# A change to a kernel

A Trainium2 kernel in Tile. Each change is traced through the code before it is run; then its result is given, and at the end why.

## The inputs

From the reference program:

~~~python
kernel_name = 'mk_conv_attn_hybrid_d4_conv_nchw96_8ba86c'
~~~

The reference program's inputs, by name, type and shape:

~~~text
x: float32 [4, 96, 64, 64]
L0_conv_ln_g: float32 [2, 96]
L0_conv_ln_b: float32 [2, 96]
L0_conv_in_w: float32 [2, 96, 384]
L0_conv_conv_w: float32 [2, 192, 4]
L0_conv_conv_b: float32 [2, 192]
L0_conv_xproj_w: float32 [2, 192, 38]
L0_conv_dt_w: float32 [2, 6, 192]
L0_conv_dt_b: float32 [2, 192]
L0_conv_A_log: float32 [2, 192, 16]
L0_conv_Dp: float32 [2, 192]
L0_conv_out_w: float32 [2, 192, 96]
L0_conv_gp_w: float32 [96, 96]
L0_conv_gp_b: float32 [96]
L0_conv_fus_w: float32 [96, 192]
L0_conv_fus_b: float32 [96]
L0_conv_bn_g: float32 [96]
L0_conv_bn_b: float32 [96]
L1_conv_conv_w: float32 [96, 1, 7, 7]
L1_conv_conv_b: float32 [96]
L1_conv_ln_g: float32 [96]
L1_conv_ln_b: float32 [96]
L1_conv_w1: float32 [96, 384]
L1_conv_b1: float32 [384]
L1_conv_w2: float32 [384, 96]
L1_conv_b2: float32 [96]
L1_conv_layer_scale: float32 [96, 1, 1]
L2_attn_Wqkv: float32 [96, 288]
L2_attn_bqkv: float32 [288]
L2_attn_Wff: float32 [96, 96]
L2_attn_bff: float32 [96]
L2_ffn_W1: float32 [384, 96]
L2_ffn_b1: float32 [384]
L2_ffn_W2: float32 [96, 384]
L2_ffn_b2: float32 [96]
L3_attn_w1: float32 [192, 96]
L3_attn_bn1_gamma: float32 [192]
L3_attn_bn1_beta: float32 [192]
L3_attn_bn1_mean: float32 [192]
L3_attn_bn1_var: float32 [192]
L3_attn_r: float32 [192, 192]
L3_attn_i: float32 [192, 192]
L3_attn_rb: float32 [192]
L3_attn_ib: float32 [192]
L3_attn_w2: float32 [96, 192]
L3_attn_bn2_gamma: float32 [96]
L3_attn_bn2_beta: float32 [96]
L3_attn_bn2_mean: float32 [96]
L3_attn_bn2_var: float32 [96]
L3_ffn_W1: float32 [384, 96]
L3_ffn_b1: float32 [384]
L3_ffn_W2: float32 [96, 384]
L3_ffn_b2: float32 [96]
~~~

## The kernel

This version passes the check below. Parts that the changes do not touch are left out, as marked.

~~~python
from contextlib import ExitStack
import numpy as np
import concourse.bass as bass
import concourse.tile as tile
from concourse import mybir
from concourse.masks import make_identity
F32 = mybir.dt.float32
F16 = mybir.dt.float16
F8 = mybir.dt.float8e5
BF16 = mybir.dt.bfloat16
AF = mybir.ActivationFunctionType
ALU = mybir.AluOpType
PSUM = bass.MemoryType.PSUM
DRAM = bass.MemoryType.DRAM
B, C, HW, L = 4, 96, 64, 4096
NT = B * L
T = 1024
NSC = L // T
MB = 512
EPS = 1e-5
DIN, NST, DTR = 192, 16, 6
HID = 384
# ... lines 23 to 26 left out
for _name, _w in (
    [(f"{k}{i}", w) for i in range(2) for k, w in (("ln_g", 1), ("ln_b", 1))]
    + [("gp_b", 1), ("fus_b", 1), ("bn_g", 1), ("bn_b", 1)]
    + [("c_b", 1), ("c_ln_g", 1), ("c_ln_b", 1), ("c_b2", 1), ("c_ls", 1)]
    + [("bff", 1), ("f2_b2", 1), ("f3_b2", 1), ("g2", 1), ("be2", 1), ("m2", 1), ("v2", 1)]
):
    V96[_name] = (_n, _w)
    _n += _w
# ... lines 35 to 41 stand in the diff
class Net:
    def __init__(self, tc, ins, out):
        self.tc, self.nc, self.ins, self.out = tc, tc.nc, ins, out
    def v(self, name, j=0, w=1):
        a = V96[name][0] + j
        return self.vec[:, a : a + w]
    def v128(self, name, j=0, w=1):
        a = V128[name][0] + j
        return self.vec128[:, a : a + w]
    def rsqrt(self, pool, src, name):
        nc = self.nc
        p, n = src.shape
# ... lines 54 to 57 left out
    def consts(self, ctx):
        tc, nc, ins = self.tc, self.nc, self.ins
        pool = ctx.enter_context(tc.tile_pool(name="const", bufs=1))
# ... lines 61 to 69 left out
        self.ident = pool.tile([128, 128], F32, name="ident")
        make_identity(nc, self.ident)
        self.center = pool.tile([C, C], F32, name="center")
        nc.vector.tensor_scalar_add(self.center, self.ident[:C, :C], -1.0 / C)
        self.stats = pool.tile([C, NT // MB, 6], F32, name="stats")
        self.osc = pool.tile([C, 1], F32, name="osc")
        self.osh = pool.tile([C, 1], F32, name="osh")
    def layer0(self, dram, scratch):
        tc, nc, ins = self.tc, self.nc, self.ins
        x_in = ins["x"]
        with ExitStack() as ctx:
# ... lines 81 to 87 stand in the diff
                t = pool.tile(shape, dtype, name=name)
                nc.sync.dma_start(t, ins[name])
                return t
            def small(rows, cols):
                return psum.tile([128, MB], F32, name="w_ps", tag="ps")[:rows, :cols]
            w_x = cp.tile([C + 1, 2, 4, DIN], F32, name="w_x")
# ... lines 94 to 107 stand in the diff
            fbias = cp.tile([C, B], F32, name="fbias")
            pooled = cp.tile([C, B * NSC], F32, name="pooled")
            with tc.tile_pool(name="l0s", bufs=1) as wk:
                in_w = load(wk, "in_w", [C, 2, HID])
                nc.scalar.activation(nega, self.v128("A", 0, 48), AF.Exp)
                nc.vector.tensor_scalar_mul(nega, nega, -1.0)
                row = load(wk, "conv_rows", [1, 2 * 4 * DIN])
                one = wk.tile([1, C + 1], F32, name="one")
                nc.vector.memset(one, 1.0)
                rows = wk.tile([C + 1, 2 * 4 * DIN], F32, name="conv_taps")
                for a in range(0, 2 * 4 * DIN, MB):
                    ps = small(C + 1, MB)
                    nc.tensor.matmul(ps, one, row[:, a : a + MB], start=True, stop=True)
                    nc.scalar.copy(rows[:, a : a + MB], ps)
                rows = rows.rearrange("p (i k d) -> p i k d", i=2, k=4)
                bias = wk.tile([C + 1, 2, DIN], F32, name="conv_bias")
                nc.sync.dma_start(bias[C:], ins["conv_bias"])
                aug = wk.tile([C, C + 1], F32, name="aug")
                for i in range(2):
                    nc.vector.tensor_scalar_mul(aug[:, :C], self.ident[:C, :C], self.v(f"ln_g{i}"))
                    nc.vector.tensor_copy(aug[:, C:], self.v(f"ln_b{i}"))
                    ps = small(C + 1, HID)
                    nc.tensor.matmul(ps, aug, in_w[:, i], start=True, stop=True)
                    for k in range(4):
# ... lines 132 to 146 stand in the diff
            n = cp.tile([C + 1, T + 3], F32, name="n")
            nc.vector.memset(n[C:], 1.0)
            dbl = cp.tile([97 + DTR, T], F32, name="dbl")
            nc.vector.memset(dbl[C:], 1.0)
            r3s = [cp.tile([C, T], BF16, name=f"r3{k}") for k in range(2)]
            for r3 in r3s:
                nc.vector.memset(r3, 0.0)
            xd = dram.tile([C, B, T], F32, name="xd")
            halves = [slice(a, a + MB) for a in range(0, T, MB)]
            AHEAD = 3
            def tile_ps(rows=C):
                return psum.tile([128, MB], F32, name="ps", tag="ps")[:rows]
            def mm(ps, w, rhs, start=True, stop=True, shift=0, **kw):
# ... lines 160 to 190 stand in the diff
                for b in range(B):
                    for s in range(NSC):
                        xt = wk.tile([128, T + 1], F32, name="gp_x", tag="hs", bufs=9)[:C, :T]
                        nc.sync.dma_start(xt, x_in[b, :, s * T : (s + 1) * T])
                        k = b * NSC + s
                        nc.vector.reduce_sum(pooled[:, k : k + 1], xt, axis=mybir.AxisListType.X)
                    yield
                pool4 = cp.tile([C, B], F32, name="pool4")
# ... lines 199 to 201 left out
                gp = cp.tile([C, B], F32, name="gp")
# ... lines 203 to 205 left out
                nc.tensor.matmul(ps, fus[:, 1, :], gp, start=True, stop=True)
# ... lines 207 to 212 left out
            def first_stage(k):
                b, s, i = items[k]
                m = made[k]
                steps = {}
                def at_slot(t):
                    def keep(f):
                        steps.setdefault(t - 24, []).append(f)
                    return keep
                @at_slot(-10)
# ... lines 222 to 227 left out
                @at_slot(-6)
                def _():
                    m["ps"] = [tile_ps(), tile_ps()]
                    for at, ps in zip(halves, m["ps"]):
                        nc.tensor.matmul(ps, self.center, m["xn"][:, at], start=True, stop=True)
                @at_slot(-5)
                def _():
                    m["sq"] = wk.tile([C, T], F32, name="sq", tag="sq")
                    for at, ps in zip(halves, m["ps"]):
                        nc.scalar.activation(m["sq"][:, at], ps, AF.Square)
                        nc.scalar.copy(n[:C, 3 + at.start : 3 + at.stop], ps)
                @at_slot(-4)
                def _():
                    m["ps"] = [tile_ps(), tile_ps()]
                    for at, ps in zip(halves, m["ps"]):
                        nc.tensor.matmul(ps, self.ones, m["sq"][:, at], start=True, stop=True)
                @at_slot(-3)
# ... lines 245 to 247 left out
                        nc.scalar.activation(ps, ps, AF.Exp, scale=-0.5)
                @at_slot(-2)
                def _():
                    for at, ps in zip(halves, m["ps"]):
                        x = n[:C, 3 + at.start : 3 + at.stop]
# ... lines 253 to 287 stand in the diff
                        nc.scalar.copy(dbl[:nb, at], ps[:nb])
                    cd = m["cd"] = dram.tile([2 * NST, T], F32, name="cd", tag="cd", bufs=2)
                    nc.sync.dma_start(cd, dbl[: 2 * NST])
                def less(r):
                    for at, ps in zip(halves, m["ps"]):
                        nc.tensor.matmul(ps[:C], part[:, r], r3[:, at], start=False, stop=True, skip_group_check=True)
                def next_part(r):
                    rows = slice(32 * r + 32, 32 * r + 64)
# ... lines 296 to 350 stand in the diff
                for s4 in range(4):
                    nc.sync.dma_start(
                        t[32 * s4 : 32 * s4 + 32], made["cd"][row + s4 : row + s4 + 1].to_broadcast([32, T])
# ... lines 354 to 380 stand in the diff
                mm(x, sel_b[:, order[t][1], :], made[k]["r3"])
                u = psum_x.tile([128, T], F32, name="u", tag="xu")
                return x, u
            def exp(m):
                k, t = divmod(m, NTL)
                h, g, j = order[t]
                col = items[k][2] * 24 + column(t)
# ... lines 388 to 391 left out
                made[k]["da", t] = da
                nc.scalar.activation(da, made[k]["dd", h, j], AF.Exp, scale=nega[:, col : col + 1])
            def times_b(m):
                k, t = divmod(m, NTL)
                h, g, j = order[t]
                u = made[k]["u", t] = wk.tile([128, T], F32, name="up", tag="up", bufs=2)
                nc.gpsimd.tensor_mul(u, made[k]["ud", h, j], made[k]["brep", g])
            def scan(m, x, u):
                k, t = divmod(m, NTL)
                b, s, i = items[k]
                h, g, j = order[t]
                if on_pool(m):
                    u = made[k].pop(("u", t))
                else:
                    nc.vector.tensor_mul(u, made[k]["ud", h, j], x)
                hs = made[k]["hs", t] = wk.tile([128, T + 1], F32, name="hs", tag="hs", bufs=9)
                col = column(t)
                st = state[:, b, i, col : col + 1]
                nc.vector.tensor_tensor_scan(hs[:, 1:], made[k].pop(("da", t)), u, 0.0 if s == 0 else st, ALU.mult, ALU.add)
            def times_c(m):
                k, t = divmod(m, NTL)
                hs = made[k]["hs", t]
                nc.gpsimd.tensor_mul(hs[:, :T], hs[:, 1:], made[k]["crep", order[t][1]])
            def keep_state(m):
                k, t = divmod(m, NTL)
                b, s, i = items[k]
# ... lines 418 to 456 stand in the diff
                        nc.scalar.activation(o[:, at], ps, AF.Identity, bias=fbias[:, b : b + 1])
# ... lines 458 to 481 stand in the diff
                    if 1 <= m <= last:
# ... lines 483 to 512 stand in the diff
            r = self.rsqrt(cp, mv[:, 1:2], "bn_r")
            nc.vector.tensor_mul(self.osc, r, self.v("bn_g"))
            nc.vector.tensor_mul(r, mv[:, 0:1], self.osc)
            nc.vector.tensor_sub(self.osh, self.v("bn_b"), r)
    def consts2(self, wk, small):
        tc, nc, ins = self.tc, self.nc, self.ins
        pool = self.pool2
        def load(name, shape, dtype=F32):
            t = pool.tile(shape, dtype, name=name)
            nc.sync.dma_start(t, ins[name])
            return t
        self.c_w1 = load("c_w1", [C, HID])
        self.c_w2 = load("c_w2", [128, 3, C])
        self.c_b1 = pool.tile([128, 3], F32, name="c_b1s")
        ps = small(128, 4)
# ... lines 528 to 531 left out
        nc.vector.tensor_add(self.c_b1, self.v128("c_b1", 0, 3), ps[:, :3])
# ... lines 533 to 539 left out
        self.wkv = load("wkv", [C + 1, 2 * C])
        self.wqt = load("wqt", [C, C + 1])
        self.wff = load("wff", [C, C])
        self.mask = load("mask", [C, C])
        self.ffn = {}
        for k in ("f2", "f3"):
            a = wk.tile([C, HID], F32, name="w1raw", tag="raww1")
            nc.sync.dma_start(a, ins[f"{k}_w1"])
            w1 = pool.tile([C, HID], F8, name=f"{k}w1q")
            nc.vector.tensor_copy(w1, a, saturate=False)
# ... lines 550 to 555 left out
            for b, src in ((b1, self.v128(f"{k}_b1", 0, 3)), (b2, self.v(f"{k}_b2"))):
                q = wk.tile(list(b.shape), F8, name="bq", tag=f"bq{b.shape[0]}{k}")
                nc.vector.tensor_copy(q, src, saturate=False)
                nc.vector.tensor_copy(b, q)
            self.ffn[k] = (w1, w2, b1, b2)
        self.a_w1 = load("a_w1", [C + 1, NF])
        rows = wk.tile([C + 1, 4, NF], F32, name="bn1_rows")
        nc.sync.dma_start(rows, ins["bn1_rows"].partition_broadcast(C + 1))
        s1 = wk.tile([C + 1, NF], F32, name="bn1_s")
        nc.scalar.activation(s1, rows[:, 3, :], AF.Sqrt, bias=self.eps[: C + 1])
        nc.vector.reciprocal(s1, s1)
        nc.vector.tensor_mul(s1, s1, rows[:, 0, :])
        nc.vector.tensor_mul(self.a_w1[:C], self.a_w1[:C], s1[:C])
        shift = wk.tile([C + 1, NF], F32, name="bn1_b")
        nc.vector.tensor_mul(shift, s1, rows[:, 2, :])
        nc.vector.tensor_sub(self.a_w1[C:], rows[C:, 1, :], shift[C:])
# ... lines 572 to 580 left out
        nc.vector.tensor_scalar_mul(gain, self.ident[:C, :C], self.s2)
# ... lines 582 to 586 left out
        self.dft1 = load("dft1", [N1, 2 * 65])
        self.twid = load("twid", [128, 2, 2 * 65])
        self.dft2 = load("dft2", [128, 3 * 128])
        self.dft64 = load("dft64", [128, 2, 128])
    def layer1(self, scratch, t):
# ... lines 592 to 595 left out
        with ExitStack() as ctx:
            xpool = ctx.enter_context(tc.tile_pool(name="l1x", bufs=1))
            xt = xpool.tile([128, C, B, NR + 4], F32, name="xt")
            cb = xpool.tile([C, 1], F32, name="cb")
            with (
                tc.manual_schedule(engines=engines),
                tc.tile_pool(name="l1a", bufs=1) as wk,
                tc.tile_pool(name="l1ap", bufs=1, space=PSUM) as psum,
            ):
                for at in (slice(0, 2), slice(NR + 2, NR + 4)):
                    nc.gpsimd.memset(xt[:, :, :, at], 0.0)
                def tokens(b, s):
                    at = slice(b * L + s * T, b * L + (s + 1) * T)
# ... lines 609 to 614 left out
                def turn(b, s):
                    for h in range(2):
                        ps = psum.tile([128, 4, C], F32, name="xt_ps", tag="xt", bufs=4)
                        for d in range(4):
                            a = b * L + s * T + (4 * h + d) * 128
                            nc.tensor.matmul(ps[:, d], t[:, a : a + 128], self.ident[:C, :C], start=True, stop=True)
# ... lines 621 to 624 left out
                        else:
                            nc.scalar.copy(dst, ps)
                chunks = [(b, s) for b in range(B) for s in range(NSC)]
                tokens(*chunks[0])
                for k, chunk in enumerate(chunks):
                    if k + 1 < len(chunks):
                        tokens(*chunks[k + 1])
# ... lines 632 to 635 left out
                def load(g):
                    w = wk.tile([128, GC, 4, 128], F32, name="band", tag="band", bufs=3)
                    nc.sync.dma_start(w, ins["band"][g])
                    return w
                def outer(g):
                    x2 = wk.tile([128, 2 * GC, B, NR], F32, name="x2", tag="x2", bufs=3)
                    at = slice(g * 2 * GC, (g + 1) * 2 * GC)
# ... lines 643 to 645 left out
                def small(rows, cols):
                    ps = psum.tile([128, 4, C], F32, name="w_ps", tag="xt", bufs=4)
                    return ps.rearrange("p a c -> p (a c)")[:rows, :cols]
                x2 = [outer(0)]
                for g in range(C // GC):
                    if g == 8:
                        self.consts2(wk, small)
                    if g % 2 == 0 and g + 2 < C // GC:
                        x2.append(outer(g // 2 + 1))
                    w = load(g)
                    ps = psum.tile([128, GC, B, NR], F32, name="cv_ps", tag="cv", bufs=4)
                    for d in range(GC):
                        c = g * GC + d
                        for k, j in enumerate((1, 0, 2)):
# ... lines 660 to 666 left out
                    else:
                        nc.scalar.copy(dst, ps)
            wk = ctx.enter_context(tc.tile_pool(name="l1w", bufs=1))
            psum = ctx.enter_context(tc.tile_pool(name="l1p", bufs=1, space=PSUM))
            acc, sq, xc, g = {}, {}, {}, {}
            def back(i):
                ps = psum.tile([C, 4, 128], F32, name="tp_ps", tag="tp")
                b, r = divmod(4 * i, NR)
                for d in range(4):
                    nc.tensor.matmul(ps[:, d], xt[:, :, b, 2 + r + d], self.ident, start=True, stop=True)
                acc[i] = wk.tile([C, MB], F32, name="acc", tag="acc", bufs=5)
                nc.vector.tensor_copy(acc[i], ps.rearrange("p r n -> p (r n)"))
            def centered(i):
# ... lines 680 to 683 left out
                xc[i] = wk.tile([C, MB], F32, name="xc", tag="xc", bufs=9)
                nc.vector.tensor_scalar_add(xc[i], ps, cb)
            def normed(i):
# ... lines 687 to 691 left out
                nc.gpsimd.tensor_mul(xc[i], xc[i], rs)
            def hidden(i):
                g[i] = wk.tile([128, 3, MB], F32, name="g", tag="g", bufs=3)
                n = xc.pop(i)
                for m in range(3):
                    ps = psum.tile([128, MB], F32, name="g_ps", tag="g", bufs=4)
                    nc.tensor.matmul(ps, self.c_w1[:, m * 128 : (m + 1) * 128], n, start=True, stop=True)
                    nc.scalar.activation(g[i][:, m, :], ps, AF.Gelu, bias=self.c_b1[:, m : m + 1])
            def out(i):
                ps = psum.tile([C, MB], F32, name="m_ps", tag="m")
                for m in range(3):
                    nc.tensor.matmul(ps, self.c_w2[:, m, :], g[i][:, m, :], start=m == 0, stop=m == 2)
                g.pop(i)
                td = t[:, i * MB : (i + 1) * MB]
                nc.vector.scalar_tensor_tensor(td, ps, self.c_b2, td, ALU.add, ALU.add)
# ... lines 707 to 727 left out
    def norm_steps(self, t, wk, psum):
        nc = self.nc
        xc, sq, rs = {}, {}, {}
        def center(i):
            a = i * MB % NT
            xc[i] = psum.tile([C, MB], F32, name="xc_ps", tag="xc", bufs=3)
# ... lines 734 to 745 left out
    def layer2(self, t, h3):
# ... lines 747 to 750 left out
        with ExitStack() as ctx:
            wk = ctx.enter_context(tc.tile_pool(name="l2w", bufs=1))
            psum = ctx.enter_context(tc.tile_pool(name="l2p", bufs=1, space=PSUM))
# ... lines 754 to 758 left out
            hs = []
# ... lines 760 to 808 left out
            def out(i):
                ps = psum.tile([C, MB], F32, name="o_ps", tag="o")
                nc.tensor.matmul(ps, g[i // NB], block(i), start=True, stop=True)
                td = t[:, i * MB : (i + 1) * MB]
                nc.vector.scalar_tensor_tensor(td, ps, self.v("bff"), td, ALU.add, ALU.add)
# ... lines 814 to 846 left out
    def ffn_steps(self, k, t, wk, psum, tags, out=None):
        nc = self.nc
        w1, w2, b1, b2 = self.ffn[k]
# ... lines 850 to 879 left out
    def qffn(self, t, k, out):
# ... lines 881 to 883 left out
        with ExitStack() as ctx:
            wk = ctx.enter_context(tc.tile_pool(name=f"{k}w", bufs=2))
            psum = ctx.enter_context(tc.tile_pool(name=f"{k}p", bufs=1, space=PSUM))
# ... lines 887 to 901 left out
    def fourier(self, dram, t, h):
# ... lines 903 to 906 left out
        its = [(u, g) for u in range(len(units)) for g in range(0, CG, G)]
        with ExitStack() as ctx:
# ... lines 909 to 914 left out
            def misc(rows):
                return pln.tile([128, MB], F32, name="m_ps", tag="m", bufs=2)[:rows]
# ... lines 917 to 930 left out
            def norm(b):
# ... lines 932 to 934 left out
                order = steps[:1]
                for one, two in zip(steps[1:], steps2):
                    order += [one, two]
                return order + steps2[-1:]
            def w1(b, n):
# ... lines 940 to 951 left out
            def over_n1(i):
# ... lines 953 to 958 left out
                for k in range(2):
# ... lines 960 to 965 left out
                    pp.append(p)
# ... lines 967 to 969 left out
            def over_n2(i):
# ... lines 971 to 980 left out
                coef = self.v128("id", 0, 96).rearrange("p (k g) -> p k g", k=2)[:, :, cg : cg + G]
# ... lines 982 to 987 left out
                for d in range(G):
                    at = slice(d * K1, (d + 1) * K1)
                    for k, (w, bias) in enumerate((("rd", "rb"), ("id", "ib"))):
                        nc.scalar.activation(
                            v[:, k, d], xr[:, at], AF.Identity, scale=self.v128(w, cg + d), bias=self.v128(bias, cg + d)
# ... lines 993 to 995 left out
            def fold(i):
# ... lines 997 to 1002 left out
                for k, (one, two, op) in enumerate(((0, 2, ALU.add), (3, 1, ALU.subtract))):
# ... lines 1004 to 1010 left out
            def over_k2(i):
# ... lines 1012 to 1015 left out
                for e in range(0, G, 3):
# ... lines 1017 to 1021 left out
                    nc.scalar.copy(
# ... lines 1023 to 1025 left out
            def row64(u):
# ... lines 1027 to 1030 left out
                nc.scalar.copy(r, ps.rearrange("p (n c) -> p n c", c=4))
                d = dram.tile([1, N2 * C], F32, name="d64", tag="d64", bufs=2)
                nc.sync.dma_start(d.rearrange("o (n g c) -> g (o n) c", n=N2, c=4), r)
                nc.sync.dma_start(bt[u][64:65].rearrange("p n c -> p (n c)"), d)
            def over_k1(u, n, kept):
# ... lines 1036 to 1041 left out
                nc.scalar.copy(kept[u, n], ps.rearrange("p n a -> p (n a)"))
# ... lines 1043 to 1053 left out
            with tc.manual_schedule(engines=engines):
                for n in range(0, N2, 2):
                    w1(0, n)
                kept = {}
                for j in range(len(its) + 12):
                    main, fill = [], []
                    ub, k = divmod(j - 2 * PER, PER)
                    if j < len(its):
                        main.append(lambda j=j: over_n1(j))
                    blocks = [(ub, n) for n in (8 * k, 8 * k + 4)] if 0 <= ub < len(units) else []
                    if 2 <= j < len(its) + 2:
                        main.append(lambda j=j: fold(j - 2))
                    if blocks:
                        main.append(lambda: over_k1(*blocks[0], kept))
                    if 1 <= j < len(its) + 1:
                        main.append(lambda j=j: over_n2(j - 1))
                    if blocks:
                        main.append(lambda: (w2(*blocks[0], kept), over_k1(*blocks[1], kept)))
                    if 3 <= j < len(its) + 3:
                        main.append(lambda j=j: over_k2(j - 3))
                    if blocks:
                        main.append(lambda: w2(*blocks[1], kept))
                    u, k = divmod(j, PER)
                    if (j - 7) % PER == 0 and 0 <= (j - 7) // PER < len(units):
                        fill.append(lambda j=j: row64((j - 7) // PER))
                    if u + 2 < len(units):
# ... lines 1080 to 1083 left out
                        else:
                            fill += [lambda b=b, n=n: w1(b, n) for n in range(8 * k, 8 * k + 8, 2)]
# ... lines 1086 to 1092 left out
def build(tc, ins, out):
    net = Net(tc, ins, out)
    with ExitStack() as ctx:
        dram = ctx.enter_context(tc.tile_pool(name="dram", bufs=1, space=DRAM))
        scratch = dram.tile([C, NT], F32, name="scratch")
        net.consts(ctx)
        net.layer0(dram, scratch)
        net.pool2 = ctx.enter_context(tc.tile_pool(name="const2", bufs=1))
        tp = ctx.enter_context(tc.tile_pool(name="t", bufs=1))
        t = tp.tile([C, NT], F32, name="t")
        net.layer1(scratch, t)
        with tc.tile_pool(name="h3", bufs=1) as hp:
            h = hp.tile([C + 1, L], F32, name="h")
            net.layer2(t, h)
# ... lines 1107 to 1113 stand in the diff
    sel_b = np.stack([(k[:, None] % 32 == 4 * g + p[None] // 32) for g in range(4)], 1)
    sel_r = (p[:, None] % 32 == p[None, :32]).astype(f32)
    part = np.zeros((C, 2, C))
    for r in range(2):
        for q in range(r + 1, 3):
            part[32 * r : 32 * r + 32, r, 32 * q : 32 * q + 32] = -np.eye(32)
    mask = ((k[:, None] // 16 == k[None] // 16) * 0.25).astype(f32)
    a, k1 = np.arange(N1), np.arange(65)
    th = 2 * np.pi * np.outer(a, k1) / N1
    dft1 = np.concatenate([np.cos(th), -np.sin(th)], 1) / 64
    th = 2 * np.pi * np.outer(np.repeat(np.arange(N2), 4), k1) / L
    tre, tim = np.cos(th), -np.sin(th)
    twid = np.stack([np.concatenate([tre, tre], 1), np.concatenate([tim, -tim], 1)], 1)
    m = np.arange(N2)
    th = 2 * np.pi * np.outer(m, m) / N2
    eye = np.eye(4)
    bc, bs = np.kron(np.cos(th), eye), np.kron(np.sin(th), eye)
    dft2 = np.concatenate([-bs, bc, bs], 1)
    th = np.pi * np.outer(2 * m + 1, m) / N2
    dft64 = np.stack([np.kron(np.cos(th), eye), np.kron(-np.sin(th), eye)], 1)
    k1 = np.arange(64)
    tok = 32 * a[None] + m[:, None]
    th = 2 * np.pi * (k1[:, None, None] * tok[None] % L) / L
    idft = np.concatenate([np.cos(th), -np.sin(th)], 0) / 64
    idft[64] = (1 - 2 * (a % 2)) / 64
    idft[[0, 64]] /= 2
    return {
        "sel_b": sel_b.astype(f32),
        "part": part.astype(f32),
        "sel_r": sel_r,
# ... lines 1144 to 1150 left out
def _bands(w):
    y, x = np.meshgrid(np.arange(2), np.arange(HW), indexing="ij")
    y, x = y.reshape(-1), x.reshape(-1)
    dx = x[:, None] - x[None] + 3
    bands = np.zeros((C, 4, 128, 128), np.float32)
    for k, pairs in enumerate(((-1,), (0,), (1,), (-2, 2))):
        for j in pairs:
            dy = 2 * j + y[:, None] - y[None] + 3
            p, q = np.nonzero((dy >= 0) & (dy < 7) & (dx >= 0) & (dx < 7))
            bands[:, k, p, q] = w[:, dy[p, q], dx[p, q]]
    return bands.reshape(C // 4, 4, 4, 128, 128).transpose(0, 3, 1, 2, 4)
def _lay_out(i):
    f = {k: np.asarray(v) for k, v in i.items()}
    m = {k[8:]: v for k, v in f.items() if k.startswith("L0_conv_")}
    c = {k[8:]: v for k, v in f.items() if k.startswith("L1_conv_")}
    a = {k[8:]: v for k, v in f.items() if k.startswith("L3_attn_")}
# ... lines 1167 to 1169 left out
    for k in ("gp_b", "fus_b", "bn_g", "bn_b"):
        v96[k] = m[k]
    v96 |= {"c_b": c["conv_b"], "c_ln_g": c["ln_g"], "c_ln_b": c["ln_b"], "c_b2": c["b2"], "c_ls": c["layer_scale"]}
    v96 |= {"bff": f["L2_attn_bff"], "f2_b2": f["L2_ffn_b2"], "f3_b2": f["L3_ffn_b2"]}
    v96 |= {"g2": a["bn2_gamma"], "be2": a["bn2_beta"], "m2": a["bn2_mean"], "v2": a["bn2_var"]}
# ... lines 1175 to 1181 stand in the diff
        v128[k] = np.tile(v.reshape(48, 4).T, (32, 1))
    vec128 = np.concatenate([v128[k].reshape(128, w) for k, (_, w) in V128.items()], 1)
    xp = m["xproj_w"]
    xp = np.concatenate([xp[..., DTR:]] * 3 + [xp[..., :DTR]], -1)
    fus = m["fus_w"].reshape(C, 2, C)
    wqkv, bqkv = f["L2_attn_Wqkv"], f["L2_attn_bqkv"]
    aug = np.concatenate([wqkv, bqkv[None]], 0)
    arrays = {
        "x": f["x"].reshape(B, C, L),
        "vec96": vec96,
        "vec128": vec128,
        "in_w": m["in_w"].transpose(1, 0, 2),
# ... lines 1194 to 1200 stand in the diff
        "gpw": m["gp_w"].T,
        "band": _bands(c["conv_w"].reshape(C, 7, 7)),
        "c_w1": c["w1"],
        "c_w2": c["w2"].reshape(3, 128, C).transpose(1, 0, 2),
        "ls_row": c["layer_scale"].reshape(1, C),
# ... lines 1206 to 1208 left out
        "bn1_rows": np.stack([a["bn1_gamma"], a["bn1_beta"], a["bn1_mean"], a["bn1_var"]])[None],
        "a_w1": np.concatenate([a["w1"].T, np.zeros((1, NF), np.float32)], 0),
        "a_w2": a["w2"],
    }
    for k in ("f2", "f3"):
        w = f"L{k[1]}_ffn_"
        arrays[f"{k}_w1"] = f[w + "W1"].T
        arrays[f"{k}_w2"] = f[w + "W2"].reshape(C, 3, 128).transpose(2, 1, 0)
    arrays |= _constants()
    return {k: np.ascontiguousarray(v) for k, v in arrays.items()}
def kernel(**inputs):
# ... lines 1220 to 1223 left out
    ins = {
        k: nc.dram_tensor(f"in_{k}", v.shape, mybir.dt.from_np(v.dtype), kind="ExternalInput").ap()
        for k, v in arrays.items()
# ... lines 1227 to 1230 left out
    r = run_bass_kernel_spmd(nc, [{f"in_{k}": v for k, v in arrays.items()}], core_ids=[0])
    return np.asarray(r.results[0]["out"]).reshape(B, C, HW, HW)
~~~

## The check

Each version is built for the chip and then run in the instruction-level simulator with its race detector on. The run must end, and the outputs must be finite and agree with the reference within bounds. A version can fail by a data race, a semaphore race, a deadlock, NaN or inf, wrong values, a read of memory that it has not written, or a refusal by the build. The simulator fills memory that was never written with NaN and refuses most reads of bytes that still belong to an earlier tile. Tile gives a tile its slot at its first write; tiles of one tag take their slots in the order in which the code first writes them, while other ready work may be reordered; a deadlock over slots is found when the kernel is built.

## Change 1, to the kernel above

~~~diff
--- before.py
+++ after.py
@@ -35,7 +35,7 @@
 NV96 = _n
 V128 = {}
 _n = 0
-for _name, _w in [("A", 48), ("Dp", 4), ("c_b1", 3), ("f2_b1", 3), ("f3_b1", 3), ("id", 48), ("rd", 48), ("rb", 48), ("ib", 48)]:
+for _name, _w in [("A", 48), ("Dp", 6), ("c_b1", 3), ("f2_b1", 3), ("f3_b1", 3), ("id", 48), ("rd", 48), ("rb", 48), ("ib", 48)]:
     V128[_name] = (_n, _w)
     _n += _w
 NV128 = _n
@@ -81,7 +81,7 @@
             cp = ctx.enter_context(tc.tile_pool(name="l0c", bufs=1))
             psum = ctx.enter_context(tc.tile_pool(name="l0p", bufs=2, space=PSUM))
             psum_x = ctx.enter_context(tc.tile_pool(name="l0x", bufs=2, space=PSUM))
-            psum_y = ctx.enter_context(tc.tile_pool(name="l0y", bufs=1, space=PSUM))
+            psum_y = ctx.enter_context(tc.tile_pool(name="l0y", bufs=2, space=PSUM))
             exp_ln = lambda: tc.keep_in_program_order(nc.scalar.preload_act_table_set(ACT_EXP_LN))
             exp_ln()
             def load(pool, name, shape, dtype=F32):
@@ -94,14 +94,14 @@
             w_z = cp.tile([C + 1, 2, DIN], F32, name="w_z")
             sel_b = cp.tile([C, 4, 128], BF16, name="sel_bq")
             part = cp.tile([C, 2, C], BF16, name="partq")
-            fo = cp.tile([128, 2, C], F32, name="fo")
-            dp = cp.tile([128, 2, 2, 128], F32, name="dp")
+            fo = cp.tile([128, 3, C], F32, name="fo")
+            dp = cp.tile([128, 2, 3, 128], F32, name="dp")
             sel_r = load(cp, "sel_r", [128, 32])
-            xproj = load(cp, "xproj", [128, 2, 2, 3 * 2 * NST + DTR])
+            xproj = load(cp, "xproj", [128, 3, 2, 3 * 2 * NST + DTR])
             dtw = cp.tile([97 + DTR, 2, DIN], F32, name="dtw")
             nc.vector.memset(dtw[:C], 0.0)
             nc.sync.dma_start(dtw[C:], ins["dtw"])
-            out_w = load(cp, "out_w", [128, 2, C])
+            out_w = load(cp, "out_w", [128, 3, C])
             fus = load(cp, "fus", [C, 2, C])
             gpw = load(cp, "gpw", [C, C])
             nega = cp.tile([128, 48], F32, name="nega")
@@ -132,15 +132,15 @@
                         nc.vector.tensor_mul(w_x[:, i, k], ps[:, :DIN], rows[:, i, k])
                     nc.vector.tensor_add(w_x[C:, i, 3], w_x[C:, i, 3], bias[C:, i])
                     nc.vector.tensor_copy(w_z[:, i], ps[:, DIN:])
-                    for h in range(2):
-                        nc.vector.tensor_scalar_mul(dp[:, i, h], self.ident, self.v128("Dp", 2 * i + h))
+                    for p in range(3):
+                        nc.vector.tensor_scalar_mul(dp[:, i, p], self.ident, self.v128("Dp", 3 * i + p))
                 nc.vector.tensor_copy(sel_b, load(wk, "sel_b", [C, 4, 128]))
                 nc.vector.tensor_copy(part, load(wk, "part", [C, 2, C]))
-                owt = load(wk, "out_wt", [C, 2 * 128])
-                for h in range(2):
+                owt = load(wk, "out_wt", [C, 3 * 128])
+                for p in range(3):
                     ps = small(128, C)
-                    nc.tensor.matmul(ps, owt[:, 128 * h : 128 * h + 128], fus[:, 0, :], start=True, stop=True)
-                    nc.vector.tensor_copy(fo[:, h, :], ps)
+                    nc.tensor.matmul(ps, owt[:, 128 * p : 128 * p + 128], fus[:, 0, :], start=True, stop=True)
+                    nc.vector.tensor_copy(fo[:, p, :], ps)
             wk = ctx.enter_context(tc.tile_pool(name="l0w", bufs=1))
             halo = cp.tile([C + 1, B, 2, 3], F32, name="halo")
             state = cp.tile([128, B, 2, 24], F32, name="state")
@@ -160,31 +160,24 @@
                 for at in halves:
                     at_in = slice(at.start + shift, at.stop + shift)
                     nc.tensor.matmul(ps[:, at], w, rhs[:, at_in], start=start, stop=stop, **kw)
-            place = [slice(a, a + MB) for a in range(0, T + MB, MB)]
-            parts = [[(slice(0, 128), at, slice(0, 128))] for at in halves]
-            parts.append([(slice(128, DIN), at, slice(64 * q, 64 * q + 64)) for q, at in enumerate(halves)])
-            def spread(w, rhs, shift, h):
-                out = []
-                for unit in parts[2 * h : 2 * h + 2]:
-                    ps = tile_ps(128)
-                    for cols, at, rows in unit:
-                        tokens = rhs[:, at.start + shift : at.stop + shift]
-                        nc.tensor.matmul(ps[rows], w[:, cols], tokens, start=True, stop=True, skip_group_check=True)
-                    out.append(ps)
-                return out
-            def mm_parts(ps, w0, w1, x, at, start=True):
-                q = slice(64 * (at.start // MB), 64 * (at.start // MB) + 64)
-                nc.tensor.matmul(ps, w0, x[:, at], start=start, stop=False)
-                nc.tensor.matmul(ps, w1[q], x[q, T:], start=False, stop=True)
-            def to_dram(x, name):
-                if x.shape[-1] == T:
-                    d = dram.tile([128, T], F32, name=name, tag=name, bufs=2)
-                    nc.sync.dma_start(d, x)
-                else:
-                    d = dram.tile([64, T], F32, name=name, tag=name, bufs=2)
-                    for q, at in enumerate(halves):
-                        nc.sync.dma_start(d[:, at], x[64 * q : 64 * q + 64])
-                return d
+            both = [(at, slice(64 * q, 64 * q + 64)) for q, at in enumerate(halves)]
+            def spread(ws, rhs, p):
+                ps = tile_ps(128)
+                for k, (w, shift) in enumerate(ws):
+                    for at, rows in both:
+                        nc.tensor.matmul(
+                            ps[rows],
+                            w[:, 64 * p : 64 * p + 64],
+                            rhs[:, at.start + shift : at.stop + shift],
+                            start=k == 0,
+                            stop=k == len(ws) - 1,
+                            skip_group_check=True,
+                        )
+                return ps
+            def join(pss, w, x, start=True):
+                for p in range(3):
+                    for ps, (at, rows) in zip(pss, both):
+                        nc.tensor.matmul(ps, w[rows, p], x[rows, p], start=start and p == 0, stop=p == 2)
             def exp_set():
                 nc.scalar.preload_act_table_set(ACT_EXP_LN)
             def global_pool():
@@ -253,35 +246,26 @@
                         nc.vector.tensor_mul(x, x, ps)
                     if s < NSC - 1:
                         nc.gpsimd.tensor_copy(halo[:, b, i], n[:, T:])
-                def conv(unit):
-                    ps = m["xc", unit] = tile_ps(128)
-                    for k in range(4):
-                        for cols, at, rows in parts[unit]:
-                            nc.tensor.matmul(
-                                ps[rows],
-                                w_x[:, i, k, cols],
-                                n[:, at.start + k : at.stop + k],
-                                start=k == 0,
-                                stop=k == 3,
-                                skip_group_check=True,
-                            )
-                for unit in range(3):
-                    at_slot(unit - 1)(lambda unit=unit: conv(unit))
-                    if unit == 0:
-                        at_slot(0)(lambda: m.update(xc=wk.tile([128, T + MB], F32, name="xc", tag="xc", bufs=2)))
-                    at_slot(unit)(lambda unit=unit: nc.scalar.copy(m["xc"][:, place[unit]], m["xc", unit]))
+                def parts_of(name, ws, rhs, slots, bufs):
+                    def into(p, ps):
+                        if p == 0:
+                            m[name] = wk.tile([128, 3, MB], F32, name=name, tag=name, bufs=bufs)
+                        nc.scalar.copy(m[name][:, p], ps)
+                    for p, (t, out) in enumerate(slots):
+                        at_slot(t)(lambda p=p: m.update({(name, p): spread(ws, rhs, p)}))
+                        at_slot(out)(lambda p=p: into(p, m[name, p]))
+                parts_of("xc", [(w_x[:, i, k], k) for k in range(4)], n, ((-1, 0), (0, 1), (2, 3)), 2)
                 @at_slot(3)
                 def _():
                     nc.scalar.activation(m["xc"], m["xc"], AF.Silu)
                     exp_set()
                 nb = 6 * NST + DTR
                 r3 = m["r3"] = r3s[k % 2]
-                @at_slot(6)
+                @at_slot(5)
                 def _():
                     m["ps"] = [tile_ps(128), tile_ps(128)]
-                    for at, ps in zip(halves, m["ps"]):
-                        mm_parts(ps[:nb], xproj[:, 0, i], xproj[:, 1, i], m["xc"], at)
-                @at_slot(7)
+                    join([ps[:nb] for ps in m["ps"]], xproj[:, :, i], m["xc"])
+                @at_slot(6)
                 def _():
                     for at, ps in zip(halves, m["ps"]):
                         nc.scalar.copy(r3[:32, at], ps[:32])
@@ -296,55 +280,42 @@
                     for at, ps in zip(halves, m["ps"]):
                         nc.scalar.copy(r3[rows, at], ps[rows])
                 for r in range(2):
-                    at_slot(8 + 2 * r)(lambda r=r: less(r))
-                    at_slot(9 + 2 * r)(lambda r=r: next_part(r))
-                def dt(h):
-                    m["ps"] = spread(dtw[:, i], dbl, 0, h)
-                def out(name, h):
-                    if h == 0:
-                        m[name] = wk.tile([128, T + MB], F32, name=name, tag=name, bufs=1 if name == "delta" else 2)
-                    for to, ps in zip(place[2 * h : 2 * h + 2], m["ps"]):
-                        nc.scalar.copy(m[name][:, to], ps)
-                at_slot(12)(lambda: dt(0))
-                at_slot(13)(lambda: out("delta", 0))
-                at_slot(13)(lambda: dt(1))
-                at_slot(14)(lambda: out("delta", 1))
-                @at_slot(15)
+                    at_slot(7 + 2 * r)(lambda r=r: less(r))
+                    at_slot(8 + 2 * r)(lambda r=r: next_part(r))
+                parts_of("delta", [(dtw[:, i], 0)], dbl, ((10, 11), (10, 11), (11, 12)), 1)
+                @at_slot(12)
                 def _():
                     (nc.scalar.activation(m["delta"], m["delta"], AF.Exp), nc.scalar.activation(m["delta"], m["delta"], AF.Ln, bias=1.0))
                     exp_set()
-                def z_in(h):
-                    m["ps"] = spread(w_z[:, i], n, 3, h)
-                at_slot(15)(lambda: z_in(0))
-                at_slot(16)(lambda: out("z", 0))
-                at_slot(16)(lambda: z_in(1))
-                at_slot(17)(lambda: out("z", 1))
-                @at_slot(16)
+                parts_of("z", [(w_z[:, i], 3)], n, ((13, 14), (13, 14), (14, 15)), 2)
+                @at_slot(13)
                 def _():
-                    m["dd"], m["ud"] = [], []
-                    for h in range(2):
-                        m["dd"].append(to_dram(m["delta"][:, T * h : T + MB * h], f"dd{h}"))
-                def du(h):
-                    to = slice(T * h, T + MB * h)
-                    u = wk.tile([128, T], F32, name="du", tag="du")[:, : T - MB * h]
-                    nc.gpsimd.tensor_mul(u, m["delta"][:, to], m["xc"][:, to])
-                    m["ud"].append(to_dram(u, f"ud{h}"))
-                at_slot(17)(lambda: du(0))
-                at_slot(21)(lambda: du(1))
+                    m["dd"] = dram.tile([DIN, T], F32, name="dd", tag="dd", bufs=2)
+                    for at, rows in both:
+                        nc.sync.dma_start(m["dd"].rearrange("(p c) t -> c p t", p=3)[:, :, at], m["delta"][rows])
+                def du(p, n):
+                    if p == 0:
+                        m["ud"] = dram.tile([DIN, T], F32, name="ud", tag="ud", bufs=2)
+                    of = slice(p, p + n)
+                    u = wk.tile([128, 2, MB], F32, name="du", tag="du")[:, :n]
+                    nc.gpsimd.tensor_mul(u, m["delta"][:, of], m["xc"][:, of])
+                    to = m["ud"].rearrange("(p c) t -> c p t", p=3)[:, of]
+                    for at, rows in both:
+                        nc.sync.dma_start(to[:, :, at], u[rows])
+                at_slot(14)(lambda: du(0, 1))
+                at_slot(20)(lambda: du(1, 2))
                 @at_slot(19)
                 def _():
                     nc.scalar.activation(m["z"], m["z"], AF.Silu)
                     exp_set()
-                for j in range(4):
-                    at_slot((19, 19, 20, 21)[j])(lambda j=j: load_d(m, "dd", 0, j))
-                    at_slot((19, 20, 22, 23)[j])(lambda j=j: load_d(m, "ud", 0, j))
-                for g, t in ((0, 20), (1, 22), (2, 25), (3, 27)):
+                for p in range(3):
+                    for j in range(2):
+                        at_slot((16, 24, 32)[p] + j)(lambda p=p, j=j: load_d(m, "dd", p, j))
+                        at_slot((18, 26, 34)[p] + j)(lambda p=p, j=j: load_d(m, "ud", p, j))
+                for g, t in ((0, 10), (1, 21), (3, 23), (2, 25)):
                     at_slot(t)(lambda g=g: load_c(m, g))
-                at_slot(18)(lambda: load_b(m, 2))
-                at_slot(22)(lambda: load_b(m, 3))
-                for j in range(2):
-                    at_slot((33, 34)[j])(lambda j=j: load_d(m, "dd", 1, j))
-                    at_slot((34, 36)[j])(lambda j=j: load_d(m, "ud", 1, j))
+                at_slot(12)(lambda: load_b(m, 3))
+                at_slot(15)(lambda: load_b(m, 2))
                 return steps
             def load_s(made, name, row, bufs):
                 t = wk.tile([128, T], F32, name=name, tag=name, bufs=bufs)
@@ -354,27 +325,28 @@
                     )
                 return t
             def load_c(made, g):
-                made["crep", g] = load_s(made, "crep", NST + 4 * g, 4)
+                made["crep", g] = load_s(made, "crep", NST + 4 * g, 5)
             def load_b(made, g):
-                made["brep", g] = load_s(made, f"brep{g}", 4 * g, 1)
-            def load_d(made, k, h, j):
-                t = wk.tile([128, T], F32, name=f"{k}b", tag=f"{k}b", bufs=5)
+                made["brep", g] = load_s(made, f"brep{g}", 4 * g, g - 1)
+            def load_d(made, k, p, j):
+                t = wk.tile([128, T], F32, name=f"{k}b", tag=f"{k}b", bufs=4)
+                row = 64 * p + 32 * j
                 for s4 in range(4):
-                    nc.sync.dma_start(t[32 * s4 : 32 * s4 + 32], made[k][h][32 * j : 32 * j + 32])
-                made[k, h, j] = t
+                    nc.sync.dma_start(t[32 * s4 : 32 * s4 + 32], made[k][row : row + 32])
+                made[k, p, j] = t
             items = [(b, s, i) for s in range(NSC) for i in range(2) for b in range(B)]
             made = [{} for _ in items]
-            order = [(0, g, j) for g in (0, 2, 1, 3) for j in range(4)]
-            order = order[:4] + order[4:6] + order[8:12] + order[12:14] + order[6:8] + order[14:16]
-            order += [(1, g, j) for g in (0, 1) for j in range(2)] + [(1, 3, 0), (1, 2, 0), (1, 2, 1), (1, 3, 1)]
-            pool_tiles = (4, 5, 10, 11, 14, 15, 20, 23)
+            eight = [(0, 0), (0, 1), (3, 0), (1, 1), (1, 0), (3, 1), (2, 0), (2, 1)]
+            order = [(p, g, j) for p in range(3) for g, j in eight]
+            pool_tiles = (2, 5, 7, 10, 13, 15, 18, 21)
+            group_starts = (0, 3, 6, 8, 11, 14, 16, 19, 22)
             NTL = len(order)
             last = len(items) * NTL
             def on_pool(m):
                 return m % NTL in pool_tiles
             def column(t):
                 h, g, j = order[t]
-                return (h * 4 + j) * 4 + g
+                return (h * 2 + j) * 4 + g
             def rep(m):
                 k, t = divmod(m, NTL)
                 x = psum_x.tile([128, T], F32, name="rep", tag="xu")
@@ -418,39 +390,37 @@
                 col = column(t)
                 if s < NSC - 1:
                     nc.scalar.copy(state[:, b, i, col : col + 1], made[k]["hs", t][:, T:])
-            def start_y(k, h):
-                y = made[k]["y"] = psum_y.tile([128, T], F32, name="y", tag="y")[:, : T - MB * h]
-                for at in place[: 2 - h]:
-                    rhs = made[k]["xc"][:, T * h + at.start : T * h + at.stop]
-                    nc.tensor.matmul(y[:, at], dp[:, items[k][2], h], rhs, start=True, stop=True)
-            def sum_y(k, ts, q):
-                for t in ts:
-                    h, g, j = order[t]
-                    nc.tensor.matmul(
-                        made[k]["y"][64 * q + 32 * j : 64 * q + 32 * j + 32] if h else made[k]["y"][32 * j : 32 * j + 32, halves[q]],
-                        sel_r,
-                        made[k]["hs", t][:, halves[q]],
-                        start=False,
-                        stop=True,
-                        skip_group_check=True,
-                    )
-            def gate(k, h):
-                z = made[k]["z"][:, T * h : T + MB * h]
-                nc.vector.tensor_mul(z, made[k]["y"], z)
+            def start_y(k, p):
+                y = made[k]["y", p] = psum_y.tile([128, MB], F32, name="y", tag="y")
+                nc.tensor.matmul(y, dp[:, items[k][2], p], made[k]["xc"][:, p], start=True, stop=True)
+            def sum_y(k, t0):
+                for q, at in enumerate(halves):
+                    for t in (t0, t0 + 1):
+                        p, g, j = order[t]
+                        row = 64 * q + 32 * j
+                        nc.tensor.matmul(
+                            made[k]["y", p][row : row + 32],
+                            sel_r,
+                            made[k]["hs", t][:, at],
+                            start=False,
+                            stop=True,
+                            skip_group_check=True,
+                        )
+            def gate(k, p):
+                z = made[k]["z"][:, p]
+                nc.vector.tensor_mul(z, made[k]["y", p], z)
             def project(k):
                 b, s, i = items[k]
-                x, z = made[k]["x"], made[k]["z"]
-                for at in halves:
-                    ps = made[k]["out", at.start] = tile_ps()
-                    nc.tensor.matmul(ps, fus[:, 0] if i else self.ident[:C, :C], x[:, at], start=True, stop=False)
-                    w = fo if i else out_w
-                    mm_parts(ps, w[:, 0], w[:, 1], z, at, start=False)
+                pss = made[k]["out"] = [tile_ps(), tile_ps()]
+                for at, ps in zip(halves, pss):
+                    w = fus[:, 0] if i else self.ident[:C, :C]
+                    nc.tensor.matmul(ps, w, made[k]["x"][:, at], start=True, stop=False)
+                join(pss, fo if i else out_w, made[k]["z"], start=False)
             def finish(k):
                 b, s, i = items[k]
                 o = wk.tile([C, T], F32, name="o", tag="sq")
                 a = b * L + s * T
-                for at in halves:
-                    ps = made[k]["out", at.start]
+                for at, ps in zip(halves, made[k]["out"]):
                     if i == 0:
                         nc.scalar.copy(o[:, at], ps)
                     else:
@@ -458,24 +428,20 @@
                         nc.vector.bn_stats(self.stats[:, (a + at.start) // MB, :], o[:, at])
                 nc.sync.dma_start(scratch[:, a : a + T] if i else xd[:, b], o)
                 made[k].clear()
-            b_slots = {1: 4, 2: 5, 6: 10, 8: 11, 11: 14, 12: 15, 15: 20, 19: 23}
-            sums = {5: [((0, 1, 2, 3), 0)], 7: [((0, 1, 2, 3), 1)], 9: [((4, 5, 6, 7), 0)], 10: [((4, 5, 6, 7), 1)]}
-            sums |= {13: [((8, 10, 9, 11), 0)], 14: [((8, 10, 9, 11), 1)], 17: [((12, 14, 13, 15), 0)]}
-            sums |= {18: [((12, 14, 13, 15), 1)], 22: [((16, 17), 0), ((16, 17), 1), ((18, 19), 0), ((18, 19), 1)]}
-            sums |= {25: [((20, 23), 0), ((20, 23), 1), ((21, 22), 0), ((21, 22), 1)]}
+            b_slots = {2: 5, 4: 7, 7: 10, 9: 13, 12: 15, 15: 18, 18: 21, 23: NTL + 2}
             engines = {mybir.EngineType.PE, mybir.EngineType.DVE, mybir.EngineType.Activation, mybir.EngineType.Pool}
             with tc.manual_schedule(engines=engines):
                 gp = global_pool()
                 stages = [first_stage(k) for k in range(len(items))]
                 first = min(stages[0])
-                for m in range(first, last + 8):
+                for m in range(first, last + 17):
                     k, t = divmod(m, NTL)
                     if 0 <= m < last:
                         scan(m, *xu)
                     if 0 <= m + 1 < last:
                         if on_pool(m + 1):
                             exp(m + 1)
-                        elif (t + 1) % NTL in (0, 6, 12, 16, 18, 21):
+                        elif (t + 1) % NTL in group_starts:
                             xu = rep(m + 1)
                     if 0 <= m + AHEAD < last and not on_pool(m + AHEAD):
                         exp(m + AHEAD)
@@ -483,30 +449,27 @@
                         times_c(m - 1)
                     if 3 <= m < last + 3:
                         keep_state(m - 3)
-                    if 0 <= m < last and t in b_slots:
+                    if -1 <= m and t in b_slots and m - t + b_slots[t] < last:
                         times_b(m - t + b_slots[t])
                     for k0 in range(max(k - 1, 0), min(k + 1, len(items))):
                         at = m - NTL * k0
-                        if at == 3:
-                            start_y(k0, 0)
-                        if at == 20:
-                            start_y(k0, 1)
-                        for ts, q in sums.get(at, ()):
-                            sum_y(k0, ts, q)
-                        if at == 19:
-                            gate(k0, 0)
-                        if at == 25:
+                        for p in range(3):
+                            if at == 8 * p + 3:
+                                start_y(k0, p)
+                            if at - 8 * p in (4, 6, 8, 10):
+                                sum_y(k0, at - 4)
+                            if at == 8 * p + 11:
+                                gate(k0, p)
+                        if at == 34:
                             made[k0]["x"] = load_x(*items[k0])
-                        if at == 26:
-                            gate(k0, 1)
-                        if at == 28:
+                        if at == 39:
                             project(k0)
-                        if at == 29:
+                        if at == 40:
                             finish(k0)
                     for k0 in range(max(k - 1, 0), min(k + 3, len(items))):
                         for f in stages[k0].get(m - NTL * k0, ()):
                             f()
-                    if m in (-20, -17, -14, -11, 3, 5):
+                    if m in (-20, -17, -14, -11, 16, 17):
                         next(gp)
             mv = cp.tile([C, 2], F32, name="mv")
             nc.vector.bn_aggr(mv, self.stats)
@@ -1107,7 +1070,7 @@
             net.fourier(dram, t, h)
         net.qffn(t, "f3", out)
 def _parts(a):
-    return np.stack([a[:128], np.concatenate([a[128:]] * 2)], 1)
+    return np.concatenate([np.moveaxis(a.reshape(3, 64, *a.shape[1:]), 0, 1)] * 2)
 def _constants():
     f32 = np.float32
     p, k = np.arange(128), np.arange(C)
@@ -1175,7 +1138,7 @@
     vec96 = np.concatenate([v96[k].reshape(C, w) for k, (_, w) in V96.items()], 1)
     v128 = {}
     v128["A"] = m["A_log"].reshape(2, 6, 32, 4, 4).transpose(4, 2, 0, 1, 3).reshape(128, 48)
-    v128["Dp"] = _parts(m["Dp"].T).transpose(0, 2, 1).reshape(128, 4)
+    v128["Dp"] = _parts(m["Dp"].T).transpose(0, 2, 1).reshape(128, 6)
     for k, v in (("c_b1", c["b1"]), ("f2_b1", f["L2_ffn_b1"]), ("f3_b1", f["L3_ffn_b1"])):
         v128[k] = v.reshape(3, 128).T
     for k, v in (("rd", np.diagonal(a["r"])), ("id", np.diagonal(a["i"])), ("rb", a["rb"]), ("ib", a["ib"])):
@@ -1194,7 +1157,7 @@
         "xproj": _parts(xp.transpose(1, 0, 2)),
         "dtw": np.concatenate([m["dt_w"].transpose(1, 0, 2), m["dt_b"][None]], 0),
         "out_w": _parts(m["out_w"][0]),
-        "out_wt": np.concatenate([m["out_w"][1].T, m["out_w"][1, 128:].T], 1),
+        "out_wt": _parts(m["out_w"][1]).transpose(2, 1, 0).reshape(C, 3 * 128),
         "conv_rows": m["conv_w"].transpose(0, 2, 1).reshape(1, -1),
         "conv_bias": m["conv_b"].reshape(1, 2, DIN),
         "fus": fus.transpose(2, 1, 0),
~~~

### Trace

1. Hunks in order.
 - V128 "Dp" goes from 4 to 6 columns.
 - `psum_y` gets bufs 2.
 - `fo`, `dp`, `xproj` and `out_w` go to three parts, as do their fill loops and `owt`.
 - `spread`/`join` replace `parts`, `mm_parts` and `to_dram`.
 - `parts_of` makes "xc" (bufs 2), "delta" (1) and "z" (2). Slots move earlier, and DRAM `dd`/`ud` are now [192, T].
 - `load_d` rings go 5 to 4, crep 4 to 5, brep3 gets 2.
 - New `order`, `pool_tiles`, `group_starts` and `column`.
 - `y` becomes one [128, 512] tile per part, with new `sum_y`, `gate` and `project`.
 - `b_slots` change, the loop ends at `last + 17`, load_x/project/finish move to 34/39/40, and `next(gp)` to 16 and 17.
 - The host side changes `_parts`, `Dp` and `out_wt`.

2. Host layout. `_parts` on [192, ...] reshapes to (3, 64, ...), moves the part axis second and doubles to 128 rows, so rows 0-63 and 64-127 both hold channel 64p+c. xproj becomes (128, 3, 2, 102), matching the tile. Dp becomes (128, 2, 3), so column 3i+p is right. `out_wt` is (96, 3, 128), so `owt[:, 128*p : 128*p+128]` is [96, 128], a legal stationary operand. Closed.

3. PSUM space. l0p: 2 tiles of one bank. l0x: 2 of two banks. l0y: 2 of one bank. The sum is 2+4+2 = 8 banks, the chip's count. Closed.

4. `has_written` in `spread`. The groups on rows 0-63 and 64-127 are both open in one bank. The Trainium skill's PSUM page says a first matmul clears bits only in the quadrants that it writes, so the groups are independent. In `join`, ps 0 takes operand rows 0-63 only and ps 1 takes rows 64-127 only, in separate banks; K=64 from partition 64 matches on both operands. `start_y` opens all of y with start=True, then `sum_y` adds 32 rows at 64q+32j. Closed.

5. Columns. "A" is laid out with column i*24 + block*4 + g, where block = channel/32. `(h * 2 + j) * 4 + g` with h=p gives block 2p+j, at most 23. Closed.

6. Pool tiles 2,5,7,10,13,15,18,21 have g = 3,3,2,3,3,2,3,3; only brep 2 and 3 are loaded, which suffices. The others run in groups {0,1},{3,4},{6}, repeated at 8 and at 16, with 22 and 23 both g=2: `group_starts` agrees. `b_slots` names each pool tile once; 23 maps to 26, tile 2 of the next item, and m=-1 serves item 0. The "up" ring never holds more than two (at m=4: 5 and 7; at m=9: 10 and 13; at m=12: 13 and 15). Closed.

7. ddb and udb rings, 4 slots. Item k's slot s runs at m = 24k+s-24. For item 0, dd p=2 loads at m=8 and 9; its slots come from p=0, whose last exps are tile 6 at m=3 and tile 7 at m=6. ud p=2 loads at m=10 and 11; p=0's last uses are tile 6's scan at m=6 and tile 7's times_b at m=4. Closed.

8. "ps" ring, 2 slots. `join` at slot 5 holds both until slot 10, where `next_part(1)` is registered before the delta spreads. Delta: spreads 0 and 1 at slot 10, copies at 11, spread 2 at 11, copy at 12. z: spreads 0 and 1 at 13, copies at 14, spread 2 at 14, copy at 15. Within a slot, `steps` keeps registration order, so the copies precede the third spread. By itself this turns over.

9. xc ring, 2 slots. xc of item 0 is last read by `start_y(0, 2)` at m=19. xc of item 2 is first written at slot 0, m = 48-24 = 24. Closed.

10. z ring, 2 slots. The first write of z is `nc.scalar.copy(m[name][:, p], ps)` for p=0 at slot 14. For item 0 that is m=-10, for item 1 m=14, for item 2 m = 48+14-24 = 38. At m=38, k=1, and `range(max(k - 1, 0), min(k + 3, len(items)))` includes item 2, so the copy is issued there. Who last reads z of item 0? `gate(0, p)` at m = 11, 19, 27 rewrites it in place, and `project` reads it: `join(pss, fo if i else out_w, made[k]["z"], start=False)`, under `if at == 39`. For item 0 that is m=39. Is z of item 0 still live when item 2 needs a slot? Yes: items 0 and 1 hold both slots at m=38, and item 0's is released only by matmuls written at m=39.

11. Could the schedule simply wait, or run project first? At m=37 (slot 13 of item 2) PE writes spreads 0 and 1, filling both "ps" slots. At m=38 ACT must copy them out, but the first copy waits for a z slot. PE's next "ps" tile is spread 2 of item 2, which needs a "ps" slot that only those copies free. `project(0)` takes its two "ps" tiles after spread 2 in the code, and tiles of one tag are first written in code order. So: z copy waits for project(0), project(0) waits behind spread 2, spread 2 waits for a "ps" slot, and the slot waits for the z copy. Reordering unrelated work does not help, because the tag order alone holds project back.

12. The earlier timing, for comparison: project was at 28 while z of item k+2 was first written at slot 16, which is k's offset 40, so the slot was free. The new values 39 and 38 cross by one step. The cycle is in the counts and does not depend on durations.

13. Remaining places. Project at m=39 also precedes z's third copy (slot 15), but that copy depends only on spread 2, so alone it would only wait. hs tile t is last used by `sum_y` near t+4, well within 9 slots. delta (bufs 1) is read by `du(1, 2)` at slot 20 and rewritten at slot 35. The gp steps at 16 and 17 lie between item 1's z copy at m=15 and item 2's centring matmuls at m=18; their inner lines are left out. Known SBUF growth is small: the rings net to zero and the weights add a few KiB; the total cannot be formed.

14. Weighing. The layout, columns, banks and the other rings hold. The z ring closes a slot cycle with the "ps" ring at item 2, certain on every schedule and met when slots are assigned in the build. The forecast is a deadlock over slots; an SBUF overflow is only a remote possibility.

Verdict before the run: it deadlocks (chance of passing: 4 in 100).

### Result

The version deadlocked.

~~~text
DeadlockException: Deadlock detected!
Tile ps_1231 (needed by I-1232, InstMatmult from kernel.py::168) is waiting for a slot of tag 'ps' (without tag= or offset=, a tile's tag is its name) of pool 'l0p' (bufs=2); all of that tag's slots are held by ps_1206, ps_1209.
Tile z_1228 (needed by I-1229, InstTensorCopy from kernel.py::253) is waiting for a slot of tag 'z' (without tag= or offset=, a tile's tag is its name) of pool 'l0w' (bufs=2); all of that tag's slots are held by z_359, z_737.
Tile crep_1378 (needed by I-1379, InstDMACopy from kernel.py::323) is waiting for a slot of tag 'crep' (without tag= or offset=, a tile's tag is its name) of pool 'l0w' (bufs=5); all of that tag's slots are held by crep_1148, crep_657, crep_882, crep_916, crep_971.
Tile ddb_1437 (needed by I-1438, InstDMACopy from kernel.py::335) is waiting for a slot of tag 'ddb' (without tag= or offset=, a tile's tag is its name) of pool 'l0w' (bufs=4); all of that tag's slots are held by ddb_1096, ddb_1114, ddb_1283, ddb_1297.
Tile x_1625 (needed by I-1626, InstDMACopy from kernel.py::204) is waiting for a slot of tag 'x' (without tag= or offset=, a tile's tag is its name) of pool 'l0w' (bufs=2); all of that tag's slots are held by x_1129, x_1239.
If the tiles on a line above must be live at the same time, raise bufs= for their tag or give some of them another tag.
  line 1192, in kernel: with tile.TileContext(nc) as tc:
~~~

## Trying a fix

Steps 10 and 11 found this. `z_1228` waits while `z_359` and `z_737` hold tag 'z'; `ps_1231` is spread 2, waiting behind `ps_1206` and `ps_1209`. Projecting at 37, before those spreads, and finishing at 38 releases both rings without a third z buffer.

~~~diff
--- before.py
+++ after.py
@@ -463,7 +463,7 @@
                         if at == 34:
                             made[k0]["x"] = load_x(*items[k0])
-                        if at == 39:
+                        if at == 37:
                             project(k0)
-                        if at == 40:
+                        if at == 38:
                             finish(k0)
                     for k0 in range(max(k - 1, 0), min(k + 3, len(items))):
~~~

At offset 37 the delta copies are written, so `project` takes both "ps" slots before the next z spreads. At 38 `finish` empties them ahead of the z copies, whose slot `project` has released. `gate(k, 2)` at 27 and `load_x` at 34 still precede it. The spreads may wait for `finish`, but nothing that `finish` needs depends on them. No space is added. The remaining risk is a hidden SBUF total or left-out lines, which weighs modestly. Chance of passing: 86 in 100.

The patched version passed the check.

The run confirms that the slot cycle is gone and that no SBUF overflow or second fault lay behind it; the patched version was not run on a chip. The patch cures the fault, and the change stays whole. It gives up room: `load_x` at 34 now leads `project` by three steps instead of five, and the next z spreads at 37 may wait for `finish` at 38.

## Why change 1 failed

The deciding rule is the stated Tile one: a slot is taken at the first write, and tiles of one tag are first written in code order, so `project` cannot take its `tile_ps()` tiles ahead of a blocked spread. Before the change `finish` had emptied those tiles at 29, and the z slot was free well before the next writer came.

On a chip. The build stops while the instructions are being ordered, so no program exists and nothing reaches a chip.

The trace in hindsight. Steps 10 and 11 decided it and hold. The recount of banks, columns, pool tiles and slot times leaves the other counted rings standing. The patched version passing settles the doubt over SBUF space in step 14, since it keeps the same tiles. Step 13 left the inner lines of `global_pool` unseen, and the pass shows no fault there. The crep and x rings were never counted, though both appear in the message as waiting; both keep their buffers and the patched version passes, so those waits followed from the cycle.

To carry over. When a change shifts stage slots and the last reader of a ring in a software pipeline, compare the last read of item k with the first write of item k+bufs on one time axis. Where the write comes earlier, check whether the reader waits, through a slot of another tag, through data or through an order that is kept, for anything that the blocked write holds back.
